# A change to a kernel

A Trainium2 kernel in Tile for eight cores. Each change is traced through the code before it is run; then its result is given, and at the end why.

## The inputs

From the reference program:

~~~python
kernel_name = 'mk_hybrid_d1_jaxref_r8_34913c'
~~~

The reference program's inputs, by name, type and shape, before any split over the cores:

~~~text
L0_attn_a_x: bfloat16 [16, 256, 128]
L0_attn_a_rms_w: bfloat16 [128]
L0_attn_a_in_W: bfloat16 [128, 512]
L0_attn_a_in_b: bfloat16 [512]
L0_attn_a_conv_w: bfloat16 [256, 4]
L0_attn_a_conv_b: bfloat16 [256]
L0_attn_a_A_log: bfloat16 [256, 16]
L0_attn_a_dbc_W: bfloat16 [256, 48]
L0_attn_a_dbc_b: bfloat16 [48]
L0_attn_a_dup_W: bfloat16 [16, 256]
L0_attn_a_dup_b: bfloat16 [256]
L0_attn_a_out_W: bfloat16 [256, 128]
L0_attn_a_out_b: bfloat16 [128]
L0_attn_b_W_in: bfloat16 [512, 128]
L0_attn_b_b_in: bfloat16 [512]
L0_attn_b_W_out: bfloat16 [128, 128]
L0_attn_b_b_out: bfloat16 [128]
L0_ffn_gate_w: bfloat16 [16, 128]
L0_ffn_expert_bias: bfloat16 [16]
L0_ffn_w_gate: bfloat16 [16, 128, 128]
L0_ffn_w_up: bfloat16 [16, 128, 128]
L0_ffn_w_down: bfloat16 [16, 128, 128]
L0_ffn_shared_gate_w: bfloat16 [128, 128]
L0_ffn_shared_up_w: bfloat16 [128, 128]
L0_ffn_shared_down_w: bfloat16 [128, 128]
~~~

## The kernel

This version passes the check below. Parts that the changes do not touch are left out, as marked.

~~~python
import numpy as np
import ml_dtypes
import concourse.bass as bass
from concourse import mybir
BF = mybir.dt.bfloat16
F32 = mybir.dt.float32
HF = mybir.dt.float16
ALU = mybir.AluOpType
# ... lines 9 to 14 stand in the diff
    nc = tc.nc
    V, S, G, T, Q = nc.vector, nc.scalar, nc.gpsimd, nc.tensor, nc.sync
    bf = ml_dtypes.bfloat16
    NB, NT, E = 2, 256, 16
    x_in = ins["L0_attn_a_x"]
    out = outs[0]
    ident_d = nc.inline_tensor(np.eye(128, dtype=np.float32).astype(bf), name="ident_c")
    cst = tc.sbuf_pool(name="cst", bufs=1)
    wk = tc.sbuf_pool(name="wk", bufs=2)
    one = tc.sbuf_pool(name="one", bufs=1)
    pw = tc.psum_pool(name="pw", bufs=6)
    pa = tc.psum_pool(name="pa", bufs=2)
    with cst as cst, wk as wk, one as one, pw as pw, pa as pa, \
            tc.manual_schedule(engines={ET.Activation, ET.SP, ET.DVE, ET.Pool, ET.PE}), \
            nc.allow_low_precision("bf16 operands, fp32 accumulation"), \
            nc.allow_non_contiguous_dma(reason="small parameter loads"):
        x0s = []
        for b in range(NB):
            x0 = cst.tile([128, 2, 128], BF, name=f"x0_{b}")
            Q.dma_start(out=x0[:], in_=x_in[b, :, :].rearrange("(p c) d -> p c d", c=2))
            x0s.append(x0)
        ident = cst.tile([128, 128], BF, name="ident")
        S.dma_start(out=ident[:], in_=ident_d[:, :])
        inW = cst.tile([128, 512], BF, name="inW")
        S.dma_start(out=inW[:], in_=ins["L0_attn_a_in_W"][:, :])
        cwb = wk.tile([128, 256, 4], BF, name="cwb", tag="hc", bufs=4)
        S.dma_start(out=cwb[:], in_=ins["L0_attn_a_conv_w"][:, :].unsqueeze(0).to_broadcast([128, 256, 4]))
        def col(name, key, n):
            t = cst.tile([128, n], BF, name=name)
            Q.dma_start(out=t[:], in_=ins[key][:].rearrange("(n p) -> p n", p=128))
# ... lines 45 to 48 left out
        cwn_b = cst.tile([128, 2, 4], BF, name="cwn_b")
        Q.dma_start(out=cwn_b[:], in_=ins["L0_attn_a_conv_w"][:, :].rearrange("(h p) k -> p h k", p=128))
        dbcW = cst.tile([128, 2, 49], BF, name="dbcW")
        V.memset(dbcW[:], 0.0)
        dsrc = ins["L0_attn_a_dbc_W"][:, :].rearrange("(h p) n -> p h n", p=128)
        S.dma_start(out=dbcW[:, :, 0:16], in_=dsrc[:, :, 0:16])
        S.dma_start(out=dbcW[:, :, 17:49], in_=dsrc[:, :, 16:48])
        dbcb = cst.tile([49, 1], BF, name="dbcb")
        V.memset(dbcb[:], 1.0)
        Q.dma_start(out=dbcb[0:16, :], in_=ins["L0_attn_a_dbc_b"][0:16].rearrange("(n o) -> n o", o=1))
        Q.dma_start(out=dbcb[17:49, :], in_=ins["L0_attn_a_dbc_b"][16:48].rearrange("(n o) -> n o", o=1))
        dupW = cst.tile([17, 256], BF, name="dupW")
        S.dma_start(out=dupW[0:16, :], in_=ins["L0_attn_a_dup_W"][:, :])
        S.dma_start(out=dupW[16:17, :], in_=ins["L0_attn_a_dup_b"][:].rearrange("(o n) -> o n", o=1))
        alog = cst.tile([128, 2, 16], BF, name="alog")
        Q.dma_start(out=alog[:], in_=ins["L0_attn_a_A_log"][:, :].rearrange("(h p) n -> p h n", p=128))
        def bcrow(name, key, n, eng=Q):
            t = cst.tile([128, n], BF, name=name)
            eng.dma_start(out=t[:], in_=ins[key][:].unsqueeze(0).to_broadcast([128, n]))
            return t
        outb = bcrow("outb", "L0_attn_a_out_b", 128, S)
        outW = cst.tile([128, 2, 128], BF, name="outW")
        mhalf = cst.tile([128, 4], F32, name="mhalf")
        G.memset(mhalf[:], -0.5)
        ones1 = cst.tile([1, 128], BF, name="ones1")
        identh = cst.tile([128, 128], HF, name="identh")
        rmsw = cst.tile([128, 1], F32, name="rmsw")
        Wc = cst.tile([128, 4, 256], HF, name="Wc")
# ... lines 77 to 79 left out
        x1b = cst.tile([128, 2], F32, name="x1b")
        dbcbf = cst.tile([49, 1], F32, name="dbcbf")
        negA = cst.tile([128, 2, 16], F32, name="negA")
        WT = {nm: cst.tile([128, 17, 128], BF, name=nm + "_T") for nm in ("w_gate", "w_up", "w_down")}
        WinT = cst.tile([128, 512], BF, name="WinT")
        WoT = cst.tile([128, 128], BF, name="WoT")
        gwT = cst.tile([128, 16], BF, name="gwT")
        eb2 = cst.tile([128, 16], F32, name="eb2")
        bin_r = cst.tile([1, 512], BF, name="bin_r")
        late = {}
        def late_loads():
            Q.dma_start(out=outW[:], in_=ins["L0_attn_a_out_W"][:, :].rearrange("(h p) n -> p h n", p=128))
            late["ebias"] = bcrow("ebias", "L0_ffn_expert_bias", 16)
            late["bout"] = bcrow("bout", "L0_attn_b_b_out", 128)
            Q.dma_start(out=bin_r[:], in_=ins["L0_attn_b_b_in"][:].rearrange("(o n) -> o n", o=1))
            Q.dma_start_transpose(out=gwT[:], in_=ins["L0_ffn_gate_w"][:, :])
            for nm in ("w_gate", "w_up", "w_down"):
                Q.dma_start_transpose(out=WT[nm][:, 16, :], in_=ins["L0_ffn_shared_" + nm[2:] + "_w"][:, :])
                Q.dma_start_transpose(out=WT[nm][:, 0:16, :].rearrange("d e i -> d (e i)"),
                                      in_=ins["L0_ffn_" + nm][:, :, :].rearrange("e i d -> (e i) d"))
            Q.dma_start_transpose(out=WinT[:], in_=ins["L0_attn_b_W_in"][:, :])
            Q.dma_start_transpose(out=WoT[:], in_=ins["L0_attn_b_W_out"][:, :])
        AF_ = cst.tile([128, 2, 2 * 16 * 32 + 2], BF, name="AQK")
# ... lines 103 to 129 stand in the diff
            G.memset(AQ[:, :, :, 10:12], 1.0)
            G.memset(AK[:, :, :, 8:10], 0.25)
            for b in range(NB):
                G.memset(Vgs[b][:], 1.0)
        def ln_stats(x, nm, rows):
            st = wk.tile([128, 2, 6], F32, name="st" + nm)
            mv = wk.tile([128, 2, 2], F32, name="mv" + nm)
            for c in range(2):
                V.bn_stats(out=st[:, c, :], in_=x[:, c, :])
            for c in range(2):
                V.bn_aggr(out=mv[:, c, :], in_=st[:, c, :])
            n = len(rows)
            ve = wk.tile([128, 2, n], F32, name="ve" + nm)
            for i, (mu, ad) in enumerate(rows):
                V.tensor_scalar(out=ve[:, :, i:i + 1], in0=mv[:, :, 1:2], scalar1=mu, scalar2=ad, op0=ALU.mult, op1=ALU.add)
            rs = wk.tile([128, 2, n], F32, name="rs" + nm)
            G.tensor_tensor(out=rs[:].rearrange("p c n -> p (c n)"), in0=ve[:].rearrange("p c n -> p (c n)"),
                            in1=mhalf[:, 0:2 * n], op=ALU.pow)
            return mv, rs
        def normed(x, mv, rs, i, nm, dt=HF):
            t = wk.tile([128, 2, 128], dt, name=nm, bufs=1 if dt == F32 else 2)
            eng = G if dt == F32 else V
            for c in range(2):
                eng.tensor_scalar(out=t[:, c, :], in0=x[:, c, :], scalar1=mv[:, c, 0:1], scalar2=rs[:, c, i:i + 1],
                                op0=ALU.subtract, op1=ALU.mult)
            return t
        def transp2(src, nm):
            ps = pw.tile([128, 2, 128], HF, name="tps" + nm, tag="w")
            for c in range(2):
                T.transpose(out=ps[:, c, :], in_=src[:, c, :], identity=identh[:])
            return ps
        def pre_stats(b):
            x0 = x0s[b]
            e1, e2 = 1e-5, 1e-6
            mv, rs = ln_stats(x0, "A", [(1.0, e1), (1.0 + e2, e1 * e2)])
            hT = wk.tile([128, 3 + NT], HF, name="hT")
            V.memset(hT[:, 0:3], 0.0)
            return dict(b=b, x0=x0, mv=mv, rs=rs, hT=hT)
        def pre_h(m):
            h = normed(m["x0"], m["mv"], m["rs"], 1, "hA")
            m["tp"] = transp2(h, "A")
        def pre_hT(m):
            V.tensor_scalar(out=m["hT"][:, 3:].rearrange("m (p c) -> m c p", c=2), in0=m["tp"][:], scalar1=rmsw[:], scalar2=None, op0=ALU.mult)
# ... lines 173 to 198 left out
        def pre_dbc(m):
            b, x1 = m["b"], m["x1"]
            pd = pw.tile([49, NT], F32, name="pd", tag="w")
            for hf in range(2):
                T.matmul(out=pd[:], lhsT=dbcW[:, hf, :], rhs=x1[:, hf, :], start=(hf == 0), stop=(hf == 1))
            dbc = wk.tile([49, NT], HF, name="dbcT")
            V.tensor_scalar(out=dbc[:], in0=pd[:], scalar1=dbcbf[:], scalar2=None, op0=ALU.add)
            bcd = nc.dram_tensor(f"bcd{b}", [32, NT], HF)
            Q.dma_start(out=bcd[:, :], in_=dbc[17:49, :])
            m["BC"] = BC = []
            for i in range(2):
                t = wk.tile([128, 16, NT], HF, name=f"bc{i}", tag="bc", bufs=4)
                for z in range(0, 16, 4):
                    Q.dma_start(out=t[:, z:z + 4, :], in_=bcd[16 * i + z:16 * i + z + 4, :].unsqueeze(0).to_broadcast([128, 4, NT]))
                BC.append(t)
            pu = m["pu"] = pw.tile([128, 2, NT], F32, name="pu", tag="w")
            for hf in range(2):
                T.matmul(out=pu[:, hf, :], lhsT=dupW[:, 128 * hf:128 * hf + 128], rhs=dbc[0:17, :], start=True, stop=True)
        def pre_g(m):
            pg = pw.tile([128, 2, NT], F32, name="pg", tag="w")
            for hf in range(2):
                T.matmul(out=pg[:, hf, :], lhsT=inW[:, 256 + 128 * hf:384 + 128 * hf], rhs=m["hT"][:, 3:], start=True, stop=True)
            sg = m["sg"] = wk.tile([128, 2, NT], HF, name="sgT")
            for hf in range(2):
                S.activation(out=sg[:, hf, :], in_=pg[:, hf, :], func=AF.Silu, bias=inb[:, 2 + hf:3 + hf])
        def pre_base(m):
            base = m["base"] = wk.tile([128, 2, 128], F32, name="baseA", tag="base", bufs=3)
            xn = normed(m["x0"], m["mv"], m["rs"], 0, "xnA", F32)
            G.tensor_tensor(out=base[:], in0=xn[:], in1=m["x0"][:], op=ALU.add)
            G.tensor_tensor(out=base[:], in0=base[:], in1=outb[:].unsqueeze(1).to_broadcast([128, 2, 128]), op=ALU.add)
        def sp_abs(m):
            m["ab"] = ab = wk.tile([128, 2, NT], F32, name="ab", tag="sq", bufs=1)
            for hf in range(2):
                S.activation(out=ab[:, hf], in_=m["pu"][:, hf], func=AF.Abs)
        def sp_log(m):
            ab = m["ab"]
            for hf in range(2):
                S.activation(out=ab[:, hf], in_=ab[:, hf], func=AF.Exp, scale=-1.0)
            for hf in range(2):
                S.activation(out=ab[:, hf], in_=ab[:, hf], func=AF.Ln, bias=1.0)
        def sp_dl(m):
            pu, ab = m["pu"], m["ab"]
            m["dl"] = dl = pw.tile([128, 2, NT], F32, name="dl", tag="w")
            m["dx"] = dx = wk.tile([128, 2, NT], HF, name="dx")
            for hf in range(2):
# ... lines 244 to 333 stand in the diff
            rep = wk.tile([128, 2, 16], F32, name="rep")
            V.tensor_scalar(out=sc[:], in0=sc[:], scalar1=1.0, scalar2=1e-9, op0=ALU.add, op1=ALU.max)
            for c in range(2):
                V.max(out=m8[:, c, :], in_=sel[:, c, :])
            for c in range(2):
                V.match_replace(out=rep[:, c, :], in_to_replace=m8[:, c, :], in_values=sel[:, c, :], imm_value=-3e38)
            V.scalar_tensor_tensor(out=sc[:], in0=rep[:], scalar=-1e38, in1=sc[:], op0=ALU.is_lt, op1=ALU.mult)
            sm = wk.tile([128, 2], F32, name="sm")
            V.reduce_sum(out=sm[:], in_=sc[:], axis=AX)
            V.reciprocal(out=sm[:], in_=sm[:])
            cb = wk.tile([128, 2, 16], HF, name="cb")
            V.scalar_tensor_tensor(out=cb[:], in0=sc[:], scalar=2.826, in1=sm[:].unsqueeze(2).to_broadcast([128, 2, 16]),
                                   op0=ALU.mult, op1=ALU.mult)
# ... lines 347 to 422 stand in the diff
            s2 = wk.tile([128, 2, 32], F32, name="s2")
            V.reduce_sum(out=s2[:], in_=sq[:], axis=AX)
# ... lines 425 to 430 stand in the diff
                for g in range(4):
                    for c in range(2):
# ... lines 433 to 503 stand in the diff
            gr = wk.tile([128, 2, 16, 8], F32, name="gr", bufs=1)
            V.tensor_tensor(out=gr[:], in0=Gt[:], in1=rd[:].unsqueeze(3).to_broadcast([128, 2, 16, 8]), op=ALU.mult)
            O = wk.tile([128, 2, 16, 8], HF, name="O")
            V.tensor_tensor(out=O[:], in0=pav[:, :, :, 0:8], in1=gr[:], op=ALU.mult)
# ... lines 508 to 523 stand in the diff
                (recv,) = cc.sems
                cc.remote_dma_broadcast_einops(every[:], x[:].rearrange("p c d -> p (c d)"), remote_sem=recv, repeat="R p f -> S p R f")
# ... lines 526 to 532 stand in the diff
        V.tensor_copy(out=identh[:], in_=ident[:])
        V.tensor_copy(out=rmsw[:], in_=rmsw_b[:])
        pre_h(m0)
        wc(0)
        wc(1)
        pre_hT(m0)
        wc(2)
        wc(3)
        pre_px(m0, 0)
        pre_px(m0, 1)
        cg = consts()
        next(cg)
        pre_h(m1)
        next(cg)
        next(cg)
        pre_hT(m1)
        for _ in cg:
            pass
        pre_x1(m0)
        pre_g(m0)
        pre_px(m1, 0)
        pre_dbc(m0)
        pre_px(m1, 1)
# ... lines 556 to 615 stand in the diff
~~~

## The check

Each version is built for the chip and then run in the instruction-level simulator with its race detector on. The run must end, and the outputs must be finite and agree with the reference within bounds. A version can fail by a data race, a semaphore race, a deadlock, NaN or inf, wrong values, a read of memory that it has not written, or a refusal by the build. The simulator fills memory that was never written with NaN and refuses most reads of bytes that still belong to an earlier tile. Tile gives a tile its slot at its first write; tiles of one tag take their slots in the order in which the code first writes them, while other ready work may be reordered; a deadlock over slots is found when the kernel is built.

## Change 1, to the kernel above

~~~diff
--- before.py
+++ after.py
@@ -9,6 +9,7 @@
 AF = mybir.ActivationFunctionType
 AX = mybir.AxisListType.X
 ET = mybir.EngineType
+SILU, LNEXP, SQRT = "silu_and_others", "natural_log_exp_and_others", "sqrt_and_others"
 def input_shard_spec():
     return {"L0_attn_a_x": (("core_a", "core_b", "hbm"), None, None)}
 def kernel(tc, ins, outs):
@@ -103,27 +104,63 @@
         AQ = AF_[:, 0, 2:1026].rearrange("p (c h r) -> p c h r", c=2, h=16)
         AK = AF_[:, 1, 0:1024].rearrange("p (c h r) -> p c h r", c=2, h=16)
         Vgs = [cst.tile([128, 2, 16, 9], BF, name=f"Vg{b}") for b in range(NB)]
+        class Ev:
+            t = None
+            def set(self, dt=0.0):
+                self.t = now[0] + dt
+        now = [0.0]
+        free = {"V": 0.0, "A": 0.0, "P": 0.0, "-": 0.0}
         table = [None]
+        streams = []
         def use_table(nm):
-            if table[0] != nm:
+            if nm and table[0] != nm:
                 S.preload_act_table_set(nm)
                 table[0] = nm
-        def run(main, *fillers):
-            fillers = list(fillers)
-            while True:
+        slots = {"bx": [0.0] * 3, "hc": [0.0] * 4, "dist": [0.0] * 10}
+        def piece(eng, dur, delay=0.0, ev=(), tab=None, need=None):
+            durs = dur if isinstance(dur, tuple) else (dur,)
+            return (eng, durs, delay, tuple(ev), tab, need)
+        def release(nm):
+            slots[nm].append(now[0])
+        def fork(gen, prio, t=None):
+            st = [prio, gen, now[0] if t is None else t, None]
+            st[3] = next(gen, None)
+            if st[3] is not None:
+                streams.append(st)
+        def pump():
+            while streams:
+                best = None
+                for st in streams:
+                    eng, durs, delay, evs, tab, need = st[3]
+                    if any(e.t is None for e in evs) or (need and not slots[need]):
+                        continue
+                    ready = max([st[2]] + [e.t for e in evs]) + delay
+                    if need:
+                        ready = max(ready, min(slots[need]))
+                    opts = []
+                    for e, d in zip(eng, durs):
+                        b = max(ready, free[e])
+                        if e == "A" and tab and table[0] != tab:
+                            b = max(ready, free[e] + 1.3)
+                        opts.append((b + d, b, e))
+                    end, b, e = min(opts)
+                    key = (round(b, 2), st[0], end)
+                    if best is None or key < best[0]:
+                        best = (key, st, b, end, e)
+                if best is None:
+                    raise RuntimeError("no stream can go on")
+                _, st, b, end, e = best
+                if st[3][5]:
+                    slots[st[3][5]].remove(min(slots[st[3][5]]))
+                if e == "A":
+                    use_table(st[3][4])
+                if e != "-":
+                    free[e] = end
+                now[0] = st[2] = end
                 try:
-                    w = next(main)
-                except StopIteration as e:
-                    return e.value
-                acc = 0.0
-                while acc < w - 0.05 and fillers:
-                    try:
-                        acc += next(fillers[0])
-                    except StopIteration:
-                        fillers.pop(0)
-        def seq(*fs):
-            for f in fs:
-                yield from f
+                    st[3] = st[1].send(e)
+                except StopIteration:
+                    streams.remove(st)
         def late_memsets():
             G.memset(ones1[:], 1.0)
             G.memset(AF_[:], 0.0)
@@ -244,90 +281,172 @@
                 V.scalar_tensor_tensor(out=dl[:, hf], in0=pu[:, hf], scalar=0.0, in1=ab[:, hf], op0=ALU.max, op1=ALU.add)
             for hf in range(2):
                 V.tensor_tensor(out=dx[:, hf], in0=dl[:, hf], in1=m["x1"][:, hf], op=ALU.mult)
-        def mamba_exps(m, g):
-            hf, q = divmod(g, 4)
-            a = m["a", g] = wk.tile([128, 4, NT], F32, name="adec", tag="dist", bufs=10)
-            G.memset(a[:, :, 0:1], 0.0)
-            for n in range(4):
-                S.activation(out=a[:, n, 1:], in_=m["dl"][:, hf, 1:], func=AF.Exp,
-                             scale=negA[:, hf, 4 * q + n:4 * q + n + 1])
+        def mamba_exps(m, pr):
+            for g in range(8):
+                hf, q = divmod(g, 4)
+                yield piece("A", 1.43, 0.1, [m["ev_dl"]], LNEXP, "dist")
+                a = m["a", g] = wk.tile([128, 4, NT], F32, name="adec", tag="dist", bufs=10)
+                G.memset(a[:, :, 0:1], 0.0)
+                for n in range(4):
+                    S.activation(out=a[:, n, 1:], in_=m["dl"][:, hf, 1:], func=AF.Exp,
+                                 scale=negA[:, hf, 4 * q + n:4 * q + n + 1])
+                m["ev_x", g].set()
         def mamba_bx(m, g):
             hf, q = divmod(g, 4)
-            bx = wk.tile([128, 4, NT], HF, name="bx", bufs=3)
+            bx = m["bx", g] = wk.tile([128, 4, NT], HF, name="bx", bufs=3)
             V.tensor_tensor(out=bx[:], in0=m["BC"][0][:, 4 * q:4 * q + 4, :],
                             in1=m["dx"][:, hf, :].unsqueeze(1).to_broadcast([128, 4, NT]), op=ALU.mult)
-            return bx
-        def mamba_acc(m, g, hc):
+        def mamba_hc(m, g):
             hf, q = divmod(g, 4)
+            yield piece("V" if g == 7 else "P", 0.62 if g == 7 else 2.08, 0.13, (), None, "hc")
+            bx = m["bx", g]
+            hc = wk.tile([128, 4, NT], HF, name="hc", bufs=4)
+            eng = V if g == 7 else G
+            eng.tensor_tensor(out=hc[:], in0=bx[:], in1=m["BC"][1][:, 4 * q:4 * q + 4, :], op=ALU.mult)
+            release("bx")
+            yield piece("-", 0.0, 0.1, [m["ev_acc", g - 1]] if g else [])
+            release("hc")
             for n in range(4):
                 T.matmul(out=m["py"][:, hf, :], lhsT=identh[:], rhs=hc[:, n, :],
                          start=(q + n == 0), stop=(q == 3 and n == 3))
-        def mamba_scan(m):
+            m["ev_acc", g].set()
+        def mamba(m, pr, ev_out, res):
+            for g in range(8):
+                for k in ("ev_x", "ev_acc"):
+                    m[k, g] = Ev()
+            m["ev_dl"] = Ev()
+            fork(mamba_exps(m, pr), pr)
+            if m["b"]:
+                yield piece("A", 1.8, 0.0, [m0["ev_x", 1]], LNEXP)
+                sp_abs(m)
+                sp_log(m)
+            yield piece("V", 1.5)
+            sp_dl(m)
+            m["ev_dl"].set(-0.6)
             m["py"] = pa.tile([128, 2, NT], F32, name="py", tag="a")
             yg = m["yg"] = wk.tile([128, 2, NT], HF, name="yg")
-            bx = mamba_bx(m, 0)
-            yield 0.6
-            prev = None
+            yield piece("V", 0.6, 0.0, [m["ev_bc"]], None, "bx")
+            mamba_bx(m, 0)
             for g in range(8):
-                hf, q = divmod(g, 4)
                 if g < 7:
-                    nbx = mamba_bx(m, g + 1)
-                    yield 0.6
+                    yield piece("V", 0.6, 0.0, (), None, "bx")
+                    mamba_bx(m, g + 1)
+                yield piece("V", 2.2, 0.1, [m["ev_x", g]])
+                bx = m["bx", g]
                 V.tensor_tensor_scan(out=bx[:].rearrange("p n t -> p (n t)"),
                                      data0=m["a", g][:].rearrange("p n t -> p (n t)"),
                                      data1=bx[:].rearrange("p n t -> p (n t)"),
                                      initial=0.0, op0=ALU.mult, op1=ALU.add)
+                release("dist")
+                fork(mamba_hc(m, g), pr)
                 if g == 5:
+                    yield piece("V", 0.34, 0.0, [m["ev_acc", 3]])
                     V.tensor_tensor(out=yg[:, 0, :], in0=m["py"][:, 0, :], in1=m["sg"][:, 0, :], op=ALU.mult)
-                if prev is not None:
-                    mamba_acc(m, g - 1, prev)
-                hc = wk.tile([128, 4, NT], HF, name="hc", bufs=4)
-                eng = V if g == 7 else G
-                eng.tensor_tensor(out=hc[:], in0=bx[:], in1=m["BC"][1][:, 4 * q:4 * q + 4, :], op=ALU.mult)
-                prev = hc
-                bx = nbx
-                if g == 7:
-                    mamba_acc(m, g, hc)
-                yield 2.2
-        def mamba_out(m):
-            yg = m["yg"]
-            yield 1.0
+            yield piece("V", 0.34, 0.5, [m["ev_acc", 7]])
             V.tensor_tensor(out=yg[:, 1, :], in0=m["py"][:, 1, :], in1=m["sg"][:, 1, :], op=ALU.mult)
             po = pw.tile([128, 2, 128], F32, name="po", tag="w")
             for c in range(2):
                 for hf in range(2):
                     T.matmul(out=po[:, c, :], lhsT=yg[:, hf, :].rearrange("d (p c) -> d c p", c=2)[:, c, :], rhs=outW[:, hf, :],
                              start=(hf == 0), stop=(hf == 1))
-            yield 0.8
+            yield piece("V", 0.34, 0.7)
             x1o = wk.tile([128, 2, 128], F32, name="xres", tag="xr", bufs=4)
             V.tensor_tensor(out=x1o[:], in0=po[:], in1=m["base"][:], op=ALU.add)
-            return x1o
+            res["x"] = x1o
+            ev_out.set()
+        def ln_emit(x, nm, rows, res):
+            yield piece("V", 0.35 + 0.7, 0.13)
+            st = wk.tile([128, 2, 6], F32, name="st" + nm)
+            mv = wk.tile([128, 2, 2], F32, name="mv" + nm)
+            for c in range(2):
+                V.bn_stats(out=st[:, c, :], in_=x[:, c, :])
+            for c in range(2):
+                V.bn_aggr(out=mv[:, c, :], in_=st[:, c, :])
+            n = len(rows)
+            ve = wk.tile([128, 2, n], F32, name="ve" + nm)
+            for i, (mu, ad) in enumerate(rows):
+                V.tensor_scalar(out=ve[:, :, i:i + 1], in0=mv[:, :, 1:2], scalar1=mu, scalar2=ad, op0=ALU.mult, op1=ALU.add)
+            yield piece("P", 0.33 + 0.33 * n, 0.1)
+            rs = wk.tile([128, 2, n], F32, name="rs" + nm)
+            G.tensor_tensor(out=rs[:].rearrange("p c n -> p (c n)"), in0=ve[:].rearrange("p c n -> p (c n)"),
+                            in1=mhalf[:, 0:2 * n], op=ALU.pow)
+            yield piece("V", 0.52, 0.1)
+            xn = normed(x, mv, rs, n - 1, "xn" + nm)
+            ps = transp2(xn, nm)
+            yield piece("V", 0.2, 0.45)
+            xT = wk.tile([128, 256], HF, name="xT" + nm)
+            V.tensor_copy(out=xT[:], in_=ps[:].rearrange("d c p -> d (c p)"))
+            res.update(mv=mv, rs=rs, xT=xT)
         groups = [[16]] + [list(range(i, i + 2)) for i in range(0, 16, 2)]
-        flags = set()
-        def ffn(x, b, li, last, pool=()):
-            mv, rs = ln_stats(x, "F", [(1.0, 1e-5)])
-            yield 0.8
-            xn = normed(x, mv, rs, 0, "xnF")
-            ps = transp2(xn, "F")
-            yield 0.6
-            xT = wk.tile([128, 256], HF, name="xTF")
-            V.tensor_copy(out=xT[:], in_=ps[:].rearrange("d c p -> d (c p)"))
-            pgt = pw.tile([128, 2, 16], F32, name="pgt", tag="w")
-            for c in range(2):
-                T.matmul(out=pgt[:, c, :], lhsT=xT[:, 128 * c:128 * c + 128], rhs=gwT[:], start=True, stop=True)
-            sc = wk.tile([128, 2, 16], F32, name="sc")
-            use_table("silu_and_others")
-            S.activation(out=sc[:], in_=pgt[:], func=AF.Tanh, scale=0.5)
-            sg = wk.tile([128, 17, 256], HF, name="sgF")
-            def gate(g):
+        def ffn_gate(f, pr):
+            sg = f["sg"] = wk.tile([128, 17, 256], HF, name="sgF")
+            for gi, g in enumerate(groups):
                 n = len(g)
+                yield piece("A", 0.05 + 0.214 * n, 0.3 if gi == 0 else 0.0, [f["ev_tanh"]], SILU)
                 ph = pw.tile([128, 2, 256], F32, name="ph", tag="w")
                 for i, e in enumerate(g):
-                    T.matmul(out=ph[:, i, :], lhsT=WT["w_gate"][:, e, :], rhs=xT[:], start=True, stop=True)
+                    T.matmul(out=ph[:, i, :], lhsT=WT["w_gate"][:, e, :], rhs=f["xT"][:], start=True, stop=True)
                 S.activation(out=sg[:, g[0]:g[0] + n, :], in_=ph[:, 0:n, :], func=AF.Silu)
-            for g in groups[:4]:
-                gate(g)
-            yield 0.8
+                f["ev_g", gi].set()
+        def ffn_up(f, pr):
+            b = f["b"]
+            for gi, g in enumerate(groups):
+                n = len(g)
+                yield piece("V", 0.07 + 0.266 * n, 0.15, [f["ev_g", gi]])
+                if gi == 0:
+                    t = f["t", 4] = wk.tile([128, 1, 256], HF, name="ttS", tag=f"ttS{b}", bufs=1)
+                    o = 0
+                else:
+                    q, o = divmod(g[0], 4)
+                    if o == 0:
+                        f["t", q] = wk.tile([128, 4, 256], HF, name="ttF", tag=f"ttF{b}", bufs=4)
+                    t = f["t", q]
+                pu = pw.tile([128, 2, 256], F32, name="puF", tag="w")
+                for i, e in enumerate(g):
+                    T.matmul(out=pu[:, i, :], lhsT=WT["w_up"][:, e, :], rhs=f["xT"][:], start=True, stop=True)
+                V.tensor_tensor(out=t[:, o:o + n, :], in0=pu[:, 0:n, :], in1=f["sg"][:, g[0]:g[0] + n, :], op=ALU.mult)
+                if gi == 0:
+                    fork(ffn_down(f, 4), pr)
+                elif o == 2:
+                    fork(ffn_comb(f, q), pr - 0.1)
+        def ffn_down(f, q):
+            yield piece("-", 0.0, 0.2, [f["ev_d0"]] if q < 4 else [])
+            if q == 4:
+                f["py"] = pa.tile([128, 2, 128], F32, name="pyF", tag="a")
+            f["nd"] += 1
+            es = [16] if q == 4 else list(range(4 * q, 4 * q + 4))
+            for i, e in enumerate(es):
+                for c in range(2):
+                    T.matmul(out=f["py"][:, c, :], lhsT=f["t", q][:, i, 128 * c:128 * c + 128], rhs=WT["w_down"][:, e, :],
+                             start=(q == 4 and c == 0), stop=(f["nd"] == 5 and i == 3), skip_group_check=True)
+            if q == 4:
+                f["ev_d0"].set()
+            if f["nd"] == 5:
+                f["ev_d"].set()
+        def ffn_comb(f, q):
+            e = yield piece(f["ceng"], (0.6, 2.1)[:len(f["ceng"])], 0.13, [f["ev_cb", q]])
+            t = f["t", q]
+            eng = V if e == "V" else G
+            eng.tensor_tensor(out=t[:], in0=t[:], in1=f["cB"][:, 4 * q:4 * q + 4, :], op=ALU.mult)
+            yield from ffn_down(f, q)
+        def ffn(x, b, li, last, pr, ev_out, res, ceng="V"):
+            f = dict(b=b, ev_tanh=Ev(), ev_d0=Ev(), ev_d=Ev(), nd=0, ceng=ceng)
+            for gi in range(len(groups)):
+                f["ev_g", gi] = Ev()
+            for q in range(4):
+                f["ev_cb", q] = Ev()
+            yield from ln_emit(x, "F", [(1.0, 1e-5)], f)
+            xT = f["xT"]
+            pgt = pw.tile([128, 2, 16], F32, name="pgt", tag="w")
+            for c in range(2):
+                T.matmul(out=pgt[:, c, :], lhsT=xT[:, 128 * c:128 * c + 128], rhs=gwT[:], start=True, stop=True)
+            yield piece("A", 0.1, 0.4, (), SILU)
+            sc = wk.tile([128, 2, 16], F32, name="sc")
+            S.activation(out=sc[:], in_=pgt[:], func=AF.Tanh, scale=0.5)
+            f["ev_tanh"].set()
+            fork(ffn_gate(f, pr), pr)
+            fork(ffn_up(f, pr), pr + 0.05)
+            yield piece("V", 1.85, 0.15)
             sel = wk.tile([128, 2, 16], F32, name="sel")
             V.tensor_tensor(out=sel[:], in0=sc[:], in1=eb2[:].unsqueeze(1).to_broadcast([128, 2, 16]), op=ALU.add)
             m8 = wk.tile([128, 2, 8], F32, name="m8")
@@ -347,76 +466,83 @@
             pc = pw.tile([16, 256], HF, name="pc", tag="w")
             for c in range(2):
                 T.transpose(out=pc[:, 128 * c:128 * c + 128], in_=cb[:, c, :], identity=identh[:])
-            yield 0.5
+            yield piece("V", 0.2, 0.45)
             cT = wk.tile([16, 256], HF, name="cT")
             V.tensor_copy(out=cT[:], in_=pc[:])
             cd = nc.dram_tensor(f"cd{b}_{li}", [16, 256], HF)
             Q.dma_start(out=cd[:, :], in_=cT[:])
-            cB = wk.tile([128, 16, 256], HF, name="cB", tag="bc", bufs=4)
-            for z in range(0, 16, 4):
-                Q.dma_start(out=cB[:, z:z + 4, :], in_=cd[z:z + 4, :].unsqueeze(0).to_broadcast([128, 4, 256]))
-            for g in groups[4:]:
-                gate(g)
-            flags.add((b, li))
-            yield 1.5
-            py = pa.tile([128, 2, 128], F32, name="pyF", tag="a")
-            first = [True]
-            def up(g, dst):
-                n = len(g)
-                pu = pw.tile([128, 2, 256], F32, name="puF", tag="w")
-                for i, e in enumerate(g):
-                    T.matmul(out=pu[:, i, :], lhsT=WT["w_up"][:, e, :], rhs=xT[:], start=True, stop=True)
-                V.tensor_tensor(out=dst[:, 0:n, :], in0=pu[:, 0:n, :], in1=sg[:, g[0]:g[0] + n, :], op=ALU.mult)
-            def down(e, src):
-                for c in range(2):
-                    T.matmul(out=py[:, c, :], lhsT=src[:, 128 * c:128 * c + 128], rhs=WT["w_down"][:, e, :],
-                             start=first[0], stop=(e == 15), skip_group_check=True)
-                    first[0] = False
-            tts = wk.tile([128, 1, 256], HF, name="ttS", tag=f"ttS{b}", bufs=1)
-            up(groups[0], tts[:])
-            down(16, tts[:, 0, :])
-            yield 0.01
-            def comb(q, t):
-                eng = G if q in pool else V
-                eng.tensor_tensor(out=t[:], in0=t[:], in1=cB[:, 4 * q:4 * q + 4, :], op=ALU.mult)
-                for i in range(4):
-                    down(4 * q + i, t[:, i, :])
-            pend = []
-            for q in range(4):
-                t = wk.tile([128, 4, 256], HF, name="ttF", tag=f"ttF{b}", bufs=3)
-                up(groups[1 + 2 * q], t[:, 0:2, :])
-                up(groups[2 + 2 * q], t[:, 2:4, :])
-                pend.append((q, t))
-                if q >= 2:
-                    comb(*pend.pop(0))
-                yield 0.01
-            for p in pend:
-                comb(*p)
-            yield 0.8
+            cB = f["cB"] = wk.tile([128, 16, 256], HF, name="cB", tag="bc", bufs=4)
+            for z in range(4):
+                Q.dma_start(out=cB[:, 4 * z:4 * z + 4, :], in_=cd[4 * z:4 * z + 4, :].unsqueeze(0).to_broadcast([128, 4, 256]))
+                f["ev_cb", z].set(5.4 + 0.8 * z)
+            yield piece("V", 0.34, 0.8, [f["ev_d"]])
             xo = wk.tile([128, 2, 128], BF if last else F32, name="xfin" if last else "xres2", tag="xfin" if last else "xr", bufs=2 if last else 4)
-            V.tensor_tensor(out=xo[:], in0=py[:], in1=x[:], op=ALU.add)
-            return xo
-        def attn_prep(x, b):
-            Vg = Vgs[b]
+            V.tensor_tensor(out=xo[:], in0=f["py"][:], in1=x[:], op=ALU.add)
+            res["x"] = xo
+            ev_out.set()
+        def attn_base(m, x):
+            yield piece("P", 2.9, 0.0)
+            X = normed(x, m["mv"], m["rs"], 0, "XB", F32)
+            base = m["base"] = wk.tile([128, 2, 128], F32, name="baseB", tag="base", bufs=3)
+            G.tensor_tensor(out=base[:], in0=X[:], in1=x[:], op=ALU.add)
+            G.tensor_tensor(out=base[:], in0=base[:], in1=late["bout"][:].unsqueeze(1).to_broadcast([128, 2, 128]), op=ALU.add)
+            m["ev_base"].set()
+        def attn_vg(m, P4s, b):
+            Vg = m["Vg"] = Vgs[b]
+            Gt = m["Gt"] = wk.tile([128, 2, 16, 8], HF, name="Gt")
+            for c in range(2):
+                for dst, r in ((Vg[:, c, :, 0:8], 2), (Gt[:, c, :, :], 3)):
+                    e = yield piece("AV", (0.17, 0.2), 0.0)
+                    if e == "A":
+                        S.copy(out=dst, in_=P4s[c][:, :, r, :])
+                    else:
+                        V.tensor_copy(out=dst, in_=P4s[c][:, :, r, :])
+        def attn_clamp(m, g):
+            AT = m["AT"]
+            for j in range(4):
+                e = yield piece("AV", (0.48, 0.6), 0.1, [m["ev_AT"], m["ev_go"]], None, None if j else "dist")
+                if j == 0:
+                    d = m["ds"][g] = wk.tile([128, 4, 2, 256], BF, name="dist", tag="dist", bufs=10)
+                ph = pw.tile([128, 2, 256], F32, name="psq", tag="w")
+                for kc in range(2):
+                    T.matmul(out=ph[:, kc, :], lhsT=AT[1][32 * j:32 * j + 12, g, 128 * kc:128 * kc + 128],
+                             rhs=AT[0][32 * j:32 * j + 12, g, :], start=True, stop=True)
+                if e == "A":
+                    S.activation(out=d[:, j, :, :], in_=ph[:], func=AF.Relu)
+                else:
+                    V.tensor_scalar(out=d[:, j, :, :], in0=ph[:], scalar1=0.0, scalar2=None, op0=ALU.max)
+            m["ev_c", g].set()
+        def attn_av(m, g):
+            yield piece("-", 0.0, 0.2)
+            d, Vg = m["ds"][g], m["Vg"]
+            for hd in range(4 * g, 4 * g + 4):
+                for qc in range(2):
+                    for kc in range(2):
+                        T.matmul(out=m["pav"][:, qc, hd, :], lhsT=d[:, hd % 4, kc, 128 * qc:128 * qc + 128], rhs=Vg[:, kc, hd, :],
+                                 start=(hd + qc + kc == 0), stop=(kc == 1), skip_group_check=True)
+            release("dist")
+            if g == 3:
+                m["ev_av"].set()
+        def attn(x, b, pr, ev_out, res, ev_sqrt, ev_lnexp):
             e1 = 1e-5
-            mv, rs = ln_stats(x, "B", [(1.0, e1), (1.0 + e1, e1 * e1)])
-            yield 1.1
-            xn = normed(x, mv, rs, 1, "xnB")
-            ps = transp2(xn, "B")
-            yield 0.5
-            xT = wk.tile([128, 256], HF, name="xTB")
-            V.tensor_copy(out=xT[:], in_=ps[:].rearrange("d c p -> d (c p)"))
-            Gt = wk.tile([128, 2, 16, 8], HF, name="Gt")
+            m = dict(ev_AT=Ev(), ev_go=Ev(), ev_av=Ev(), ev_base=Ev(), ds={})
+            for g in range(4):
+                m["ev_c", g] = Ev()
+            yield from ln_emit(x, "B", [(1.0, e1), (1.0 + e1, e1 * e1)], m)
+            xT = m["xT"]
+            fork(attn_base(m, x), pr + 0.5)
             P4s = []
             for c in range(2):
                 pp = pw.tile([128, 512], F32, name="pp", tag="w")
                 T.matmul(out=pp[:], lhsT=ones1[:], rhs=bin_r[:], start=True, stop=False)
                 T.matmul(out=pp[:], lhsT=xT[:, 128 * c:128 * c + 128], rhs=WinT[:], start=False, stop=True)
                 P4s.append(pp[:].rearrange("t (h r i) -> t h r i", h=16, r=4))
-            yield 0.6
+            yield piece("V", 0.8, 0.6)
             for c in range(2):
                 V.tensor_scalar(out=AQ[:, c, :, 0:8], in0=P4s[c][:, :, 0, :], scalar1=-2.0, scalar2=None, op0=ALU.mult)
                 V.tensor_copy(out=AK[:, c, :, 0:8], in_=P4s[c][:, :, 1, :])
+            fork(attn_vg(m, P4s, b), pr + 0.3)
+            yield piece("V", 1.9)
             sq = wk.tile([128, 2, 32, 8], F32, name="sq", tag="sq", bufs=1)
             for i, A_ in enumerate((AQ, AK)):
                 V.tensor_tensor(out=sq[:, i].rearrange("p (c h) r -> p c h r", c=2), in0=A_[:, :, :, 0:8], in1=A_[:, :, :, 0:8], op=ALU.mult)
@@ -425,6 +551,7 @@
             hi = AF_[:, :, 0:1024].rearrange("p s (g r) -> p s g r", r=32)
             V.tensor_copy(out=hi[:, :, :, 10], in_=s2[:])
             V.tensor_tensor(out=hi[:, :, :, 11], in0=s2[:], in1=hi[:, :, :, 10], op=ALU.subtract)
+            yield piece("-", 0.0, 0.1)
             pss = []
             for i, A_ in enumerate((AQ, AK)):
                 ps = pw.tile([128, 4, 256], BF, name="psT", tag="w")
@@ -433,71 +560,38 @@
                         T.transpose(out=ps[:, g, 128 * c:128 * c + 128],
                                     in_=A_[:, c, 4 * g:4 * g + 4, :].rearrange("p h r -> p (h r)"), identity=ident[:])
                 pss.append(ps)
-            for c in range(2):
-                if b == 0:
-                    S.copy(out=Vg[:, c, :, 0:8], in_=P4s[c][:, :, 2, :])
-                    S.copy(out=Gt[:, c, :, :], in_=P4s[c][:, :, 3, :])
-                else:
-                    V.tensor_copy(out=Vg[:, c, :, 0:8], in_=P4s[c][:, :, 2, :])
-                    V.tensor_copy(out=Gt[:, c, :, :], in_=P4s[c][:, :, 3, :])
-            X = normed(x, mv, rs, 0, "XB", F32)
-            base = wk.tile([128, 2, 128], F32, name="baseB", tag="base", bufs=3)
-            G.tensor_tensor(out=base[:], in0=X[:], in1=x[:], op=ALU.add)
-            G.tensor_tensor(out=base[:], in0=base[:], in1=late["bout"][:].unsqueeze(1).to_broadcast([128, 2, 128]), op=ALU.add)
-            yield 1.0
-            AT = []
+            AT = m["AT"] = []
             for i in range(2):
+                e = yield piece("AV", (0.9, 0.6), 0.9 if i == 0 else -0.5)
                 t = wk.tile([128, 4, 256], BF, name=f"AT{i}", bufs=2)
-                if i and b == 0:
+                if e == "A":
                     S.copy(out=t[:], in_=pss[i][:])
                 else:
                     V.tensor_copy(out=t[:], in_=pss[i][:])
                 AT.append(t)
-            return dict(AT=AT, Gt=Gt, Vg=Vg, base=base)
-        def attn_s(m, on_act):
-            AT = m["AT"]
-            ds = m["ds"] = []
+            m["ev_AT"].set(0.3)
+            m["ev_go"].set()
             for g in range(4):
-                d = wk.tile([128, 4, 2, 256], BF, name="dist", tag="dist", bufs=10)
-                ds.append(d)
-                for j in range(4):
-                    ph = pw.tile([128, 2, 256], F32, name="psq", tag="w")
-                    for kc in range(2):
-                        T.matmul(out=ph[:, kc, :], lhsT=AT[1][32 * j:32 * j + 12, g, 128 * kc:128 * kc + 128],
-                                 rhs=AT[0][32 * j:32 * j + 12, g, :], start=True, stop=True)
-                    if j in on_act:
-                        S.activation(out=d[:, j, :, :], in_=ph[:], func=AF.Relu)
-                    else:
-                        V.tensor_scalar(out=d[:, j, :, :], in0=ph[:], scalar1=0.0, scalar2=None, op0=ALU.max)
-                if on_act:
-                    attn_sqrt(m, g)
-                yield 1.5 if on_act else 2.4
-        def attn_sqrt(m, g):
-            use_table("sqrt_and_others")
-            S.activation(out=m["ds"][g][:], in_=m["ds"][g][:], func=AF.Sqrt)
-        def attn_w(m):
-            ds, Vg = m["ds"], m["Vg"]
-            use_table("natural_log_exp_and_others")
-            pav = m["pav"] = pa.tile([128, 2, 16, 9], F32, name="pav", tag="a")
-            first = True
-            for q in range(0, 8, 2):
-                d = ds[q // 2]
+                fork(attn_clamp(m, g), pr + 0.01 * g)
+            for g in range(4):
+                yield piece("A", 1.8, 0.1, [m["ev_c", g], ev_sqrt], SQRT)
+                S.activation(out=m["ds"][g][:], in_=m["ds"][g][:], func=AF.Sqrt)
+            m["pav"] = pa.tile([128, 2, 16, 9], F32, name="pav", tag="a")
+            for g in range(4):
+                d = m["ds"][g]
                 ls = []
+                yield piece("A", 1.9, 0.0, [ev_lnexp], LNEXP)
                 for z in range(2):
                     l = wk.tile([128, 2, 2, 256], F32, name="lw")
                     S.activation(out=l[:], in_=d[:, 2 * z:2 * z + 2], func=AF.Ln, bias=1e-4)
                     ls.append(l)
                 for z in range(2):
+                    yield piece("A", 0.95, 0.0, (), LNEXP)
                     S.activation(out=d[:, 2 * z:2 * z + 2], in_=ls[z][:], func=AF.Exp, scale=-2.0)
-                for hd in range(2 * q, 2 * q + 4):
-                    for qc in range(2):
-                        for kc in range(2):
-                            T.matmul(out=pav[:, qc, hd, :], lhsT=d[:, hd % 4, kc, 128 * qc:128 * qc + 128], rhs=Vg[:, kc, hd, :],
-                                     start=first, stop=(kc == 1), skip_group_check=True)
-                            first = False
-                yield 3.9
-        def attn_post(m):
-            Gt, base, pav = m["Gt"], m["base"], m["pav"]
+                fork(attn_av(m, g), pr)
+            res["ev_act"].set()
+            yield piece("V", 1.5, 0.6, [m["ev_av"]])
+            Gt, pav = m["Gt"], m["pav"]
             rd = wk.tile([128, 2, 16], F32, name="rd")
             V.tensor_scalar(out=rd[:], in0=pav[:, :, :, 8], scalar1=1e-4, scalar2=None, op0=ALU.add)
             V.reciprocal(out=rd[:], in_=rd[:])
@@ -508,16 +602,17 @@
             ps = pw.tile([128, 2, 128], HF, name="tpsO", tag="w")
             for c in range(2):
                 T.transpose(out=ps[:, c, :], in_=O[:, c].rearrange("p h i -> p (h i)"), identity=identh[:])
-            yield 0.6
+            yield piece("V", 0.2, 0.5)
             OT = wk.tile([128, 2, 128], HF, name="OT")
             V.tensor_copy(out=OT[:], in_=ps[:])
             po = pw.tile([128, 2, 128], F32, name="poB", tag="w")
             for c in range(2):
                 T.matmul(out=po[:, c, :], lhsT=OT[:, c, :], rhs=WoT[:], start=True, stop=True)
-            yield 0.6
+            yield piece("V", 0.34, 0.5, [m["ev_base"]])
             xo = wk.tile([128, 2, 128], F32, name="xres3", tag="xr", bufs=4)
-            V.tensor_tensor(out=xo[:], in0=po[:], in1=base[:], op=ALU.add)
-            return xo
+            V.tensor_tensor(out=xo[:], in0=po[:], in1=m["base"][:], op=ALU.add)
+            res["x"] = xo
+            ev_out.set()
         def gather(x, b):
             every = wk.tile([128, 8, 256], BF, name=f"every{b}", tag="dist", bufs=10)
             with tc.collective(replica_groups=[list(range(8))], shared_outs=[every[:]], sems=1) as cc:
@@ -526,7 +621,7 @@
                 cc.wait_inc(recv, 16, acquire=[every[:]])
             o = out[:, :, :].rearrange("(r b) (p c) d -> b p r (c d)", b=2, c=2)
             Q.dma_start(out=o[b], in_=every[:])
-        use_table("silu_and_others")
+        use_table(SILU)
         m0 = pre_stats(0)
         m1 = pre_stats(1)
         late_memsets()
@@ -556,60 +651,35 @@
         sp_abs(m0)
         pre_x1(m1)
         pre_g(m1)
-        use_table("natural_log_exp_and_others")
+        use_table(LNEXP)
         S.activation(out=negA[:], in_=alog[:], func=AF.Exp)
         V.tensor_scalar(out=negA[:], in0=negA[:], scalar1=-1.0, scalar2=None, op0=ALU.mult)
         pre_base(m0)
         sp_log(m0)
-        sp_dl(m0)
         pre_dbc(m1)
+        pre_base(m0)
         pre_base(m1)
         late_loads()
-        for g in range(8):
-            mamba_exps(m0, g)
-            if g == 1:
-                sp_abs(m1)
-                sp_log(m1)
-        scan0 = mamba_scan(m0)
-        for g in range(5):
-            next(scan0)
-        sp_dl(m1)
-        for _ in scan0:
-            pass
-        for g in range(8):
-            mamba_exps(m1, g)
-        scan1 = mamba_scan(m1)
-        V.tensor_scalar(out=eb2[:], in0=late["ebias"][:], scalar1=2.0, scalar2=None, op0=ALU.mult)
-        xa = run(mamba_out(m0), scan1)
-        xa = run(ffn(xa, 0, 0, False), scan1)
-        res = {}
-        def chain1():
-            yield from scan1
-            x = yield from mamba_out(m1)
-            res["xb"] = yield from ffn(x, 1, 0, False)
-        def chain0():
-            x = yield from attn_post(aa)
-            res["xa"] = yield from ffn(x, 0, 1, True)
-        c1 = chain1()
-        aa = run(attn_prep(xa, 0), c1)
-        while (1, 0) not in flags:
-            next(c1)
-        run(attn_s(aa, (0, 1, 2, 3)), c1)
-        for _ in c1:
-            pass
-        w0 = attn_w(aa)
-        next(w0)
-        ab = run(attn_prep(res["xb"], 1), w0)
-        run(attn_s(ab, ()), w0)
-        for _ in w0:
-            pass
-        for g in range(4):
-            attn_sqrt(ab, g)
-        run(chain0())
-        w1 = attn_w(ab)
-        for _ in w1:
-            pass
-        gather(res["xa"], 0)
-        xb = run(attn_post(ab))
-        xb = run(ffn(xb, 1, 1, True))
-        gather(xb, 1)
+        m0["ev_bc"], m1["ev_bc"] = Ev(), Ev()
+        m0["ev_bc"].t, m1["ev_bc"].t = 0.0, 8.0
+        R = [dict(ev_act=Ev()), dict(ev_act=Ev())]
+        done = Ev()
+        done.t = 0.0
+        evs = {k: Ev() for k in ("m0", "m1", "f00", "f10", "a0", "a1", "f01", "f11")}
+        def batch0():
+            yield from mamba(m0, 1, evs["m0"], R[0])
+            V.tensor_scalar(out=eb2[:], in0=late["ebias"][:], scalar1=2.0, scalar2=None, op0=ALU.mult)
+            yield from ffn(R[0]["x"], 0, 0, False, 1, evs["f00"], R[0])
+            yield from attn(R[0]["x"], 0, 1, evs["a0"], R[0], done, done)
+            yield from ffn(R[0]["x"], 0, 1, True, 4, evs["f01"], R[0])
+        def batch1():
+            yield from mamba(m1, 2, evs["m1"], R[1])
+            yield from ffn(R[1]["x"], 1, 0, False, 2, evs["f10"], R[1])
+            yield from attn(R[1]["x"], 1, 2, evs["a1"], R[1], R[0]["ev_act"], evs["f01"])
+        fork(batch0(), 1, 0.0)
+        fork(batch1(), 2, 0.0)
+        pump()
+        gather(R[0]["x"], 0)
+        fork(ffn(R[1]["x"], 1, 1, True, 1, evs["f11"], R[1]), 1)
+        pump()
+        gather(R[1]["x"], 1)
~~~

### Trace

1. Hunks in order.
- Table-set names are added.
- `run`/`seq` become `Ev`, `piece`, `fork` and `pump`, with modelled slots for bx 3, hc 4 and dist 10.
- Mamba is split into exps, hc and main streams.
- `ln_emit` is new. The ffn splits into gate, up, down and comb streams; ttF goes from bufs 3 to 4.
- Attention splits into base, vg, clamp and av streams.
- `gather` is unchanged apart from context lines.
- The tail drops the early `sp_dl(m0)`, adds a second `pre_base(m0)`, and uses `batch0`/`batch1` and two `pump()` calls.

2. Does `pump` work as Python? `fork` takes the first piece with `next(gen, None)`, and later resumes use `st[1].send(e)`, so `e = yield piece(...)` gets the engine letter. `ffn_comb` with `ceng="V"` builds `(0.6, 2.1)[:1]`, which zips with "V". `batch0` is forked first, so `m0["ev_x", 1]` exists when `batch1` names it. `ev_bc` is set on both dicts before the forks. `streams.remove(st)` meets the same list object. The driver holds.

3. Can the driver stop with "no stream can go on"? m0: `sp_dl` sets `ev_dl`, the exps take 8 of 10 dist entries, and each scan releases one. m1 starts at `m0["ev_x", 1]`, and its exps wait for its own `ev_dl`. A clamp stream needs one entry per g, 4 in total, and m1 holds at most 8, which its scans hand back. Attention 1 waits for `R[0]["ev_act"]` and `evs["f01"]`; both come from batch 0, which never waits on batch 1. No circular event is found.

4. Emission order against real slots. All five engines are under `manual_schedule`, so a slot whose last reader is emitted after the new tile's first write could block a queue. For bx, `release("bx")` follows the hc multiply. For dist, the release follows the scan or the av matmuls. For hc, `release("hc")` precedes its four matmuls, which looks early; no yield lies between them, so nothing can be emitted in the gap. Every new dist, bx or hc tile is therefore emitted after the last reader of the slot it takes. `cwb` also has tag hc, and its consumer `wc` is called before the pump; that body is not printed.

5. PSUM tag w has 6 slots and no model. Tiles that live across a yield are `pu`, `dl`, the ln `ps`, `pgt`, `pc`, `po`, the two `pp` and the two `psT`. `ph`, `puF` and `psq` are written and read in one step.
- Early: pu0 stays live while `pre_dbc(m1)` makes pd1 and pu1, then dl0 and dl1. That is about three.
- Middle: attention 0 holds 2 pp + 2 psT = 4, batch 1 holds dl1 or one of ps/pgt/pc, and one passing tile makes 6.
- `po` of m1 comes after scan 7, hence after all exps have read dl1, so those two do not add.
- Late: attention 1 holds 4, ffn 0 holds 1, and one passes, for 6.

Eight would need both attentions in preparation together. Batch 1 starts a scan phase later and loses ties to priority 1, so this is unlikely in the model.

6. Tag a has 2 slots. Each batch has one of `py`, `pyF` or `pav` at a time. For example, `pyF` is first written in `ffn_down(f, 4)`, after `yg[:, 1]` has read `py`. Two suffice.

7. Accumulation flags in `ffn_down`. Is the start certain to be first? q == 4 is the only step with `start`, at c == 0, and the others wait for `ev_d0`. The c == 1 columns find clear bits and overwrite, as the PSUM page of the Trainium skill describes for a matmul without `first_mm`. `nd` reaches 5 only on the last group. For `pav`, `start=(hd + qc + kc == 0)` fires in g 0, whose av stream becomes ready 0.2 after its exps and well before g 1's.

8. `py` at g == 5. The old code read `py[:, 0, :]` before any hf 1 matmul; now `mamba_hc` for g 4 may be emitted earlier and its start clears the whole bank's bits. Is hf 0 lost? py is 2 × 256 × 4 = 2048 bytes, one bank, and only bits are cleared, so the data stays readable. `ev_acc` keeps g 3's last matmul before g 4's first, so no further add reaches hf 0. The passing code already reads `pu[:, 0]` after a start at hf 1. Reading while the hf 1 group is open is allowed by the PSUM page when synchronised, and Tile orders same-bank accesses.

9. The second `pre_base(m0)`: the base tag has bufs=3, so m0, m0 again and m1 fill it. The fourth tile, attention 0, can take the first m0 tile, whose only accesses are the emitted Pool operations. The fifth takes m0's second, last read by `x1o`. The value is recomputed identically, so only Pool time is lost.

10. Tags with few buffers.
- sq, bufs 1: `ab` of m1 is emitted after `m0["ev_x", 1]`, which follows `sp_dl(m0)`, the last reader of m0's `ab`. `sq` comes much later.
- xr, 4: at most two per batch; `xres3` waits for `ev_base`, so the old x has been read.
- bc, 4: the first cB comes after m0's last reads of its BC tiles.
- lw, 2: attention 1 logs wait for f01, so the sets do not mix.
- ttF, 4 per batch: q 0..3 each have their own.

11. Reads before writes. `eb2` is written after mamba 0 is emitted and read by ffn 1 only after mamba 1, whose scans share VectorE at lower priority. `Vg` and `Gt` come from `attn_vg`, with no event guarding `attn_av`. Can av be emitted first? The four short pieces are ready when AQ/AK are written and may take ScalarE or VectorE; av comes after AT, clamps, sqrt, Ln and Exp, many microseconds later in the model. `AF_` is shared by both batches, but attention 0's transposes are emitted before attention 1 rewrites it.

12. Operands. GpSimd touches no PSUM: hc, base, pow and `a[:, :, 0:1]` are SBUF. Each `V.tensor_tensor` has at most one PSUM input. Table sets are chosen before each ScalarE piece that names one; Relu and Copy, which the others use, appear in every set. SBUF growth is 2 × 2048 = 4096 bytes; the large printed tags (dist 40 KiB, bc 32, sgF 17, ttF 16, WT about 13, and the rest) come to about 190 KiB against about 208, so space holds.

13. Weighing: the riskiest points are the uncounted w slots and the reliance on modelled time for `attn_vg`. The first stays within 6 by step 5, and the second is covered by the early fork `fork(attn_vg(m, P4s, b), pr + 0.3)`. No printed line leads to a certain fault, so a pass is the forecast, with a slot deadlock as the main alternative.

Verdict before the run: it passes the check (chance of passing: 77 in 100).

### Result

The version passed the check.

## Why change 1 passed

A near version deadlocked:

~~~text
concourse.bass_interp.DeadlockException: Deadlock detected!
Tile bx_463 (needed by I-464, InstTensorTensor from kernel.py::290) is waiting for a slot of tag 'bx' (without tag= or offset=, a tile's tag is its name) of pool 'wk' (bufs=3); all of that tag's slots are held by bx_436, bx_440, bx_459.
If the tiles on a line above must be live at the same time, raise bufs= for their tag or give some of them another tag.
Core 0, ins I-471, InstTensorScalarPtr from kernel.py::332 deadlocked waiting for instruction I-464, InstTensorTensor from kernel.py::290 to start in instruction I-471
[cut]
~~~

From that version to this one (the hunks that bear on the fault; 5 others are left out):

~~~diff
--- before.py
+++ after.py
@@ -117,7 +117,10 @@
                 S.preload_act_table_set(nm)
                 table[0] = nm
-        def piece(eng, dur, delay=0.0, ev=(), tab=None):
+        slots = {"bx": [0.0] * 3, "hc": [0.0] * 4, "dist": [0.0] * 10}
+        def piece(eng, dur, delay=0.0, ev=(), tab=None, need=None):
             durs = dur if isinstance(dur, tuple) else (dur,)
-            return (eng, durs, delay, tuple(ev), tab)
+            return (eng, durs, delay, tuple(ev), tab, need)
+        def release(nm):
+            slots[nm].append(now[0])
         def fork(gen, prio, t=None):
             st = [prio, gen, now[0] if t is None else t, None]
@@ -129,8 +132,10 @@
                 best = None
                 for st in streams:
-                    eng, durs, delay, evs, tab = st[3]
-                    if any(e.t is None for e in evs):
+                    eng, durs, delay, evs, tab, need = st[3]
+                    if any(e.t is None for e in evs) or (need and not slots[need]):
                         continue
                     ready = max([st[2]] + [e.t for e in evs]) + delay
+                    if need:
+                        ready = max(ready, min(slots[need]))
                     opts = []
                     for e, d in zip(eng, durs):
@@ -146,4 +151,6 @@
                     raise RuntimeError("no stream can go on")
                 _, st, b, end, e = best
+                if st[3][5]:
+                    slots[st[3][5]].remove(min(slots[st[3][5]]))
                 if e == "A":
                     use_table(st[3][4])
@@ -292,10 +299,12 @@
         def mamba_hc(m, g):
             hf, q = divmod(g, 4)
-            yield piece("V" if g == 7 else "P", 0.62 if g == 7 else 2.08, 0.13)
+            yield piece("V" if g == 7 else "P", 0.62 if g == 7 else 2.08, 0.13, (), None, "hc")
             bx = m["bx", g]
             hc = wk.tile([128, 4, NT], HF, name="hc", bufs=4)
             eng = V if g == 7 else G
             eng.tensor_tensor(out=hc[:], in0=bx[:], in1=m["BC"][1][:, 4 * q:4 * q + 4, :], op=ALU.mult)
+            release("bx")
             yield piece("-", 0.0, 0.1, [m["ev_acc", g - 1]] if g else [])
+            release("hc")
             for n in range(4):
                 T.matmul(out=m["py"][:, hf, :], lhsT=identh[:], rhs=hc[:, n, :],
@@ -322,9 +326,9 @@
             m["py"] = pa.tile([128, 2, NT], F32, name="py", tag="a")
             yg = m["yg"] = wk.tile([128, 2, NT], HF, name="yg")
-            yield piece("V", 0.6, 0.0, [m["ev_bc"]])
+            yield piece("V", 0.6, 0.0, [m["ev_bc"]], None, "bx")
             mamba_bx(m, 0)
             for g in range(8):
                 if g < 7:
-                    yield piece("V", 0.6)
+                    yield piece("V", 0.6, 0.0, (), None, "bx")
                     mamba_bx(m, g + 1)
                 yield piece("V", 2.2, 0.1, [m["ev_x", g]])
~~~

In manual-schedule emission, a new tile can wait for a slot whose freeing reader is emitted only later. The printed message shows the wait itself: I-464 needs tile `bx_463`, and all three bx slots are held by `bx_436`, `bx_440` and `bx_459`. I-471 then waits for I-464 to start.

By the hunk headers `def mamba_hc` is line 292 of the near version, so line 290, I-464, is the multiply in `mamba_bx`; line 332, I-471, stands two lines below the scan's `piece` and is very likely a later scan. Likely all three held tiles still lacked their scan and their `mamba_hc` multiply, which the pump had placed behind I-464. The message does not name those readers.

The near version's `piece` had no `need`, so both batches' main streams could emit a bx write whenever modelled time allowed. In this version `piece("V", 0.6, 0.0, (), None, "bx")` is skipped by `(need and not slots[need])` until an entry exists. The pump removes an entry when it picks the piece, and `release("bx")` stands after the hc multiply, the tile's last reader. So a fourth bx write is emitted only after a reader chain that frees a slot.

Three entries also suffice for two batches in the driver. A stream holds at most the tile being scanned and the next one, so either a free entry exists, one is being returned by hc, or some stream holds two and can scan. The rule comes from the message and the code.

On a chip. No chip run of this version is shown, and a pass in the simulator leaves that open.

The trace in hindsight. Step 4 decided it: it tied each new bx, hc or dist write to the emission of the previous reader.

Step 5 is false in "Tiles that live across a yield are": its list omits `tpsO` (and `poB`, unless its `po` stands for both tiles), each written before a `yield` and read after it in `attn`.

Step 3 is incomplete: it counts dist but not the three bx entries shared by both batches, and bx is the tag on which the near version stopped. Its "never waits on batch 1" is true of events only: a bx, hc or dist piece of batch 0 can wait for an entry that batch 1 holds.

Steps 5 and 11 rest on modelled time and priorities for w, `attn_vg`, `eb2` and `AF_`. Step 12's "about 190 KiB" is a guess, since the tags it names come to about 118 KiB. The pass settles those doubts for this build's schedule in the simulator only. The closing ranking put bx below w and `attn_vg`.

To carry over. When a kernel under a manual schedule merges streams that share a tile tag, check that each new tile's first write is emitted only after the last reader of the slot it takes, counting all streams together against `bufs`.
